# A change to a kernel

A Trainium2 kernel in Tile. Each change is traced through the code before it is run; then its result is given, and at the end why.

## The inputs

From the reference program:

~~~python
kernel_name = 'mk_pixart_seq_d1_seqx_r4_5fe24f'
~~~

The reference program's inputs, by name, type and shape:

~~~text
x: float32 [16, 256, 256]
cond_1024: float32 [16, 256]
ctx_1024: float32 [16, 256, 256]
L0_xcond_W_mod: float32 [256, 1536]
L0_xcond_b_mod: float32 [1536]
L0_xcond_W_qkv: float32 [256, 768]
L0_xcond_b_qkv: float32 [768]
L0_xcond_W_proj: float32 [256, 256]
L0_xcond_b_proj: float32 [256]
L0_xcond_W_qc: float32 [256, 256]
L0_xcond_b_qc: float32 [256]
L0_xcond_W_kvc: float32 [256, 512]
L0_xcond_b_kvc: float32 [512]
L0_xcond_W_cproj: float32 [256, 256]
L0_xcond_b_cproj: float32 [256]
L0_xcond_W_mlp1: float32 [256, 1024]
L0_xcond_b_mlp1: float32 [1024]
L0_xcond_W_mlp2: float32 [1024, 256]
L0_xcond_b_mlp2: float32 [256]
~~~

## The kernel

This version passes the check below. Parts that the changes do not touch are left out, as marked.

~~~python
from collections import defaultdict
from itertools import islice, zip_longest
from contextlib import ExitStack
import concourse.bass as bass
import concourse.tile as tile
from concourse import mybir
from concourse.masks import make_identity
from concourse._compat import with_exitstack
F32 = mybir.dt.float32
F32R = mybir.dt.float32r
AF = mybir.ActivationFunctionType
ALU = mybir.AluOpType
AX = mybir.AxisListType
P = 128
# ... lines 15 to 23 left out
):
    nc = tc.nc
    B, N, H = x.shape
# ... lines 27 to 29 left out
    NT = N // P
# ... lines 31 to 43 left out
    PE = InOrder(nc.tensor, True)
    ACT, DVE, POOL, SP = (InOrder(e, True) for e in (nc.scalar, nc.vector, nc.gpsimd, nc.sync))
    const = ctx.enter_context(tc.tile_pool(name="const", bufs=1))
    work = ctx.enter_context(tc.tile_pool(name="work", bufs=2))
    dram = ctx.enter_context(tc.tile_pool(name="dram", bufs=2, space=bass.MemoryType.DRAM))
    psum = ctx.enter_context(tc.tile_pool(name="psum", bufs=2, space=bass.MemoryType.PSUM))
    LONG, SHORT = "ga", "ring"
# ... lines 51 to 62 left out
    mxs = const.tile([P, 4, 80], F32, name="mxs")
    POOL.memset(mxs, 0.0)
    mxs = [mxs[:, i] for i in range(4)]
# ... lines 66 to 93 left out
    X = {}
    def tok(ap, b):
        return ap[b].rearrange("(t p) h -> p t h", p=P)
    def load_x(b):
        X[b] = work.tile([P, NT, H], F32, tag="x", name=f"x_{b}", bufs=6)
        SP.dma_start(X[b], tok(x, b))
    brow = const.tile([32, P], F32, name="brow")
    def stage(w_ap, c0, name, tag="pt", bufs=5, t=None, q=SP):
        if t is None:
# ... lines 103 to 109 left out
    def split(hi, lo, src, eng=POOL, hp=0):
        (DVE, POOL, ACT)[E_['HP'][hp]].tensor_copy(hi, src) if E_['HP'][hp] < 2 else ACT.copy(hi, src)
        eng.tensor_tensor(lo, src, hi, ALU.subtract)
# ... lines 113 to 128 left out
    gd = dram.tile([B, 4, H], F32, name="gd", bufs=1)
    cd = dram.tile([1, H], F32, name="cd", bufs=1)
    st = psum.tile([P, 2, 512], F32, tag="st", name="st", bufs=1)
    sp = [psum.tile([P, 512], F32, tag=f"s{i}", name=f"s{i}", bufs=1) for i in range(2)]
    spots = []
    def cols(dst, src, rhs, bias, name, stack=False, more=0.0):
        pst = st[:, len(spots) % 2, 2 * B * len(spots):]
        spots.append(name)
# ... lines 137 to 143 left out
        DVE.scalar_tensor_tensor(dst, pst[:, :n * B].rearrange("p (n b) -> p n b", b=B), more,
                                 bias.unsqueeze(2).to_broadcast([P, n, B]), ALU.add, ALU.add)
# ... lines 146 to 151 left out
    def f_load():
        X[0] = work.tile([P, NT, H], F32, tag="x", name="x_0", bufs=6)
        ACT.dma_start(X[0], tok(x, 0))
        for i, r in enumerate((BQKV, BQC)):
# ... lines 156 to 163 left out
    def f_silu():
        ACT.activation(dummy, mhalf, AF.Tanh)
        ACT.activation(th, c_sb, AF.Tanh, scale=0.5)
        DVE.scalar_tensor_tensor(th, th, 1.0, c_sb, ALU.add, ALU.mult)
# ... lines 168 to 173 left out
    def f_brow():
        pst = sp[1][:, :32]
# ... lines 176 to 190 left out
    def f_lo(i):
        w = (Wq, Wk, Wv)[i]
        if i < 2:
            POOL.tensor_tensor(chunks_of(w[1]), apart((wq, wk)[i]), chunks_of(w[0]), ALU.subtract)
        else:
            POOL.tensor_tensor(w[1], wv, w[0], ALU.subtract)
# ... lines 197 to 199 left out
    def f_mod(k):
# ... lines 201 to 205 left out
        DVE.tensor_tensor(cpT[:, 6 + k:8 + k], pst[:, :KC * B].rearrange("p (n b) -> p n b", b=B),
                          bT[:, BMOD + 6 + k:BMOD + 8 + k].unsqueeze(2).to_broadcast([P, KC, B]), ALU.add)
        if k:
            DVE.tensor_scalar(sc1[:, 1], cpT[:, 8:10], 1.0, None, ALU.add)
    def setup_rest():
        gb = work.tile([B, 2, 2, H], F32, tag="pt", name="gb", bufs=5)
        gA, bb = gb[:, 0], gb[:, 1]
# ... lines 213 to 224 left out
        POOL.tensor_tensor(gA[:, 0], gA[:, 0], bb[:, 0], ALU.add)
# ... lines 226 to 230 left out
        POOL.tensor_tensor(gA[:, 1], gA[:, 1], bb[:, 1], ALU.add)
        POOL.tensor_tensor(gA[:, 1], gA[:, 1], gA[:, 0], ALU.mult)
        SP.dma_start(gd[:, 0:2], gA)
# ... lines 234 to 240 left out
        POOL.tensor_tensor(bc, cs, bc, ALU.add)
# ... lines 242 to 246 left out
        split(Wp[0], Wp[1], wp)
        yield
        wqc, wvc = stage(W_qc, 0, "wqc_f", "c", 2), stage(W_kvc, H, "wvc_f", "x1", 6)
        split(chunks_of(Wkc[0]), chunks_of(Wkc[1]), apart(wkc))
        yield
        split(chunks_of(Wqc[0]), chunks_of(Wqc[1]), apart(wqc))
        yield
        split(Wvc[0], Wvc[1], wvc)
        yield
        split(Wcp[0], Wcp[1], wcp)
    class Box:
        pass
    def layernorm(src, name):
        o = Box()
        def stats():
            o.st = work.tile([P, NT, 6], F32, tag="bnst", bufs=4, name=f"st_{name}")
            for t in range(NT):
                DVE.bn_stats(o.st[:, t], src()[:, t])
        def rstd(power=True):
            o.mv = work.tile([P, NT, 2], F32, tag="bnmv", bufs=4, name=f"mv_{name}")
            for t in range(NT):
                DVE.bn_aggr(o.mv[:, t], o.st[:, t])
# ... lines 269 to 271 left out
        def pow():
            POOL.tensor_scalar(o.rs, o.mv[:, :, 1], EPS, None, ALU.add)
            POOL.tensor_tensor(o.rs, o.rs, mhalf, ALU.pow)
        def apply(eng=E_['LN'].get(name[0])):
            o.xn = work.tile([P, NT, H], F32, tag="xn", name=f"xn_{name}", bufs=3)
            for t in range(NT):
                if eng == "act":
                    ACT.activation(o.xn[:, t], src()[:, t], AF.Identity, bias=o.nb[:, t:t + 1],
                                   scale=o.rs[:, t:t + 1])
                elif eng == "dve":
                    DVE.tensor_scalar(o.xn[:, t], src()[:, t], o.mv[:, t, 0:1], o.rs[:, t:t + 1],
                                      ALU.subtract, ALU.mult)
                else:
                    if t == 0:
                        POOL.tensor_scalar(o.st[:, :, 0], o.mv[:, :, 0], -1.0, None, ALU.mult)
                    POOL.tensor_scalar(o.xn[:, t], src()[:, t], o.st[:, t, 0:1], o.rs[:, t:t + 1],
                                       ALU.add, ALU.mult)
        def apply_half(t, eng=POOL):
            if t == 0:
                o.xn = work.tile([P, NT, H], F32, tag="xn", name=f"xn_{name}", bufs=3)
                eng.tensor_scalar(o.xn[:, t], src()[:, t], o.mv[:, t, 0:1], o.rs[:, t:t + 1],
                                   ALU.subtract, ALU.mult)
            else:
                ACT.activation(o.xn[:, t], src()[:, t], AF.Identity, bias=o.nb[:, t:t + 1],
                               scale=o.rs[:, t:t + 1])
        def rstd_bias():
            rstd(False)
            o.nb = work.tile([P, NT], F32, tag="rstd", name=f"nb_{name}", bufs=4)
            DVE.tensor_scalar(o.nb, o.mv[:, :, 0], -1.0, None, ALU.mult)
# ... lines 301 to 303 left out
        def apply_bias():
            o.nb = work.tile([P, NT], F32, tag="rstd", name=f"nb_{name}", bufs=4)
            DVE.scalar_tensor_tensor(o.nb, o.mv[:, :, 0], -1.0, o.rs, ALU.mult, ALU.mult)
        o.apply_half, o.apply_bias = apply_half, apply_bias
        def stat(t):
            if t == 0:
                o.st = work.tile([P, NT, 6], F32, tag="bnst", bufs=4, name=f"st_{name}")
            DVE.bn_stats(o.st[:, t], src()[:, t])
        o.steps, o.pow, o.stat = [stats, rstd, apply], pow, stat
        return o
    def transposed(src, name, scale=None, pool=False):
        o = Box()
        def place(tag=SHORT):
            o.ps = ps_gen(f"psT_{name}", tag)
        def turn(fs=range(KC)):
            if len(fs) == KC:
                place()
            for f in fs:
                for t in range(NT):
                    PE.transpose(o.ps[:, f * N + t * P:f * N + (t + 1) * P],
                                 src()[:, t, f * P:(f + 1) * P], ident)
        def half(h, behind=None):
            rows = slice(64 * h, 64 * h + 64)
            for f in range(KC):
                for t in range(NT):
                    c = f * N + t * P + 64 * h
                    i = PE.transpose(o.ps[:, c:c + 64], src()[rows, t, f * P:(f + 1) * P], ident[rows, rows])
                    if behind is not None:
                        tc.add_manual_dep(i.ins, behind.ins.name, mybir.DependencyInfo(
                            mybir.DependencyClass.Sync, mybir.DependencyReason.DATA), reason="lanes of one bank")
                        behind = None
                    yield i
        o.half = half
        def high():
            hi = work.tile([P, KC, N], F32R, tag="xTh", name=f"xTh_{name}", bufs=4)
            lo = work.tile([P, KC, N], F32R, tag="xTl", name=f"xTl_{name}", bufs=4)
            o.xT = (hi, lo)
            if scale is None:
                ACT.copy(hi.rearrange("p k n -> p (k n)"), o.ps)
            else:
                for f in range(KC):
                    ACT.activation(hi[:, f], o.ps[:, f * N:(f + 1) * N], AF.Identity, scale=scale[f])
        def low():
            hi, lo = o.xT
            if scale is None:
                DVE.tensor_tensor(lo.rearrange("p k n -> p (k n)"), o.ps,
                                  hi.rearrange("p k n -> p (k n)"), ALU.subtract)
            else:
                for f in range(KC):
                    DVE.scalar_tensor_tensor(lo[:, f], o.ps[:, f * N:(f + 1) * N], scale[f],
                                             hi[:, f], ALU.mult, ALU.subtract)
        def full():
            o.y = work.tile([P, KC, N], F32, tag="y", name=f"y_{name}", bufs=1)
            if scale is None:
                ACT.copy(o.y.rearrange("p k n -> p (k n)"), o.ps)
            else:
                for f in range(KC):
                    ACT.activation(o.y[:, f], o.ps[:, f * N:(f + 1) * N], AF.Identity, scale=scale[f])
        def rest_pool():
            hi, lo = o.xT
            POOL.tensor_tensor(lo, o.y, hi, ALU.subtract)
        def low_pool():
            full()
            rest_pool()
        o.full, o.rest_pool, o.place = full, rest_pool, place
        o.parts = [turn, high, low]
        o.low_pool = low_pool
        o.turn, o.high, o.low = turn, high, low_pool if pool else low
# ... lines 372 to 386 left out
    def lane(o, half):
        rows = slice(half * 64, half * 64 + 64)
        for low in (False, True):
            for f in range(2):
                for k in range(KC):
                    for a, b in (((1, 0),) if low else ((0, 0), (0, 1))):
                        xT, W = o.src.xT, o.W
                        x_, w_ = xT[a][rows, k], W[b][rows, k]
                        if o.tok:
                            x_ = x_[:, f * P:(f + 1) * P]
                        else:
                            w_ = w_[:, f * P:(f + 1) * P]
                        i = PE.matmul(o.ps[:, f * N:(f + 1) * N], *((x_, w_) if o.tok else (w_, x_)),
                                      start=o.fresh, stop=(half == 1 and low and k == KC - 1),
                                      skip_group_check=True)
                        if half and o.behind:
                            tc.add_manual_dep(i.ins, o.behind.ins.name, mybir.DependencyInfo(
                                mybir.DependencyClass.Sync, mybir.DependencyReason.DATA), reason="lanes of one bank")
                            o.behind = None
                        o.fresh = False
                        yield i
    def begin_of(x, tag=None):
        x.ps, x.fresh, x.behind = ps_gen(f"ps_{x.name}", tag or (LONG if x.tok else SHORT)), True, None
    def side_by_side(x, y):
        return [lane(o, half) if o else iter(()) for half, o in enumerate((x, y))]
# ... lines 412 to 417 left out
    def run(steps, n=12):
        for _ in islice(steps, n):
            pass
    def to_stack(W, src, bias, dst, which, name):
# ... lines 422 to 424 left out
        def first():
            o.ps = ps_gen(f"ps_{name}", SHORT)
            mm3(o.ps[:, 0:N], W, 0, src.xT)
        def third():
            mm3(o.ps[:, N:], W, 1, src.xT)
        def second():
            third()
            high()
        def high():
            o.hi = work.tile([P, KC, N], F32R, tag="qkh", name=f"h_{name}", bufs=3)
            for f in range(KC):
                i = ACT.activation(o.hi[:, f], o.ps[:, f * N:(f + 1) * N], AF.Identity, bias=bias[f])
                if f == 0:
                    o.copied = i
        def low():
            if name == "k0":
                gap(work, 64, "gap_l")
            o.lo = work.tile([P, KC, N], F32R, tag="qkl", name=f"l_{name}", bufs=3)
            if name == "k0":
                gap(work, 192 + 128, "gap_mx")
            for f in range(KC):
                DVE.scalar_tensor_tensor(o.lo[:, f], o.ps[:, f * N:(f + 1) * N], bias[f], o.hi[:, f],
                                         ALU.add, ALU.subtract)
        def low_pool():
            o.lo = work.tile([P, KC, N], F32R, tag="qkl", name=f"l_{name}", bufs=3)
            y = work.tile([P, KC, N], F32, tag="y", name=f"y_{name}", bufs=1)
            for f in range(KC):
                ACT.activation(y[:, f], o.ps[:, f * N:(f + 1) * N], AF.Identity, bias=bias[f])
            POOL.tensor_tensor(o.lo, y, o.hi, ALU.subtract)
        def send(part, q=SP):
            row = (0, 3 - lo_row, lo_row)[part]
            q.dma_start(dst[row:row + 4 * 31 + 1:4].bitcast(F32), (o.hi if part < 2 else o.lo).bitcast(F32))
        def send_some(part, gs, q=SP):
            row, src = (0, 3 - lo_row, lo_row)[part], o.hi if part < 2 else o.lo
            for g in gs:
                q.dma_start(dst[row:row + 4 * 31 + 1:4, 2 * g:2 * g + 2].bitcast(F32),
                            src[g:g + 4 * 31 + 1:4].bitcast(F32))
# ... lines 462 to 471 stand in the diff
        o.parts = [first, second, low]
        o.third = third
        o.low_pool = low_pool
        o.high, o.low = high, low
        o.send_high = lambda: [send(part) for part in range(2)]
        o.send_low = lambda: send(2)
        o.steps = [first, second]
        return o
    def to_v(W, src, vt, name):
        o = Box()
        o.W, o.src, o.tok, o.name = W, src, True, f"v_{name}"
        def first():
            o.ps = ps_gen(f"psv_{name}", LONG)
            mm3_tok(o.ps[:, 0:H], src.xT, 0, W)
        def second():
            mm3_tok(o.ps[:, H:], src.xT, 1, W)
            keep()
        def keep():
            ACT.copy(vt[:, :, :, 0:2 * HD:2], o.ps.rearrange("p (t h i) -> p t h i", t=NT, h=NH))
        o.steps = [first, second]
        o.keep = keep
        return o
    X1 = {}
    G = {}
    X2d = dram.tile([B, N, H], F32, name="x2d", bufs=1)
    def load(u):
        if u.kind == "s":
            load_x(u.b)
        else:
            u.ct = work.tile([P, NT, H], F32, tag="c", name=f"c_{u.b}")
            SP.dma_start(u.ct, tok(ctxt, u.b))
    def bc_t(ap):
        return ap.unsqueeze(1).to_broadcast([P, NT, H])
    def build_pre(u):
        b = u.b
        if u.kind == "s":
            ln = layernorm(lambda: X[b], f"s{b}")
            u.ln = [ln]
            T = transposed(lambda: ln.xn, f"s{b}", [sc1[:, 0, f, b:b + 1] for f in range(KC)])
            u.T = [T]
            u.K = to_stack(Wk, T, [bqkv[:, 2 + f, b:b + 1] for f in range(KC)], u.k, 1, f"k{b}")
            u.Q = to_stack(Wq, T, [bqkv[:, f, b:b + 1] for f in range(KC)], u.q, 0, f"q{b}")
            u.V = to_v(Wv, T, u.v, f"s{b}")
        else:
# ... lines 516 to 520 left out
            u.T = [Tc, Tx]
            u.K = to_stack(Wkc, Tc, [bP[:, 1, 1, f:f + 1] for f in range(KC)], u.k, 1, f"kc{b}")
            u.Q = to_stack(Wqc, Tx, [bP[:, 1, 0, f:f + 1] for f in range(KC)], u.q, 0, f"qc{b}")
            u.V = to_v(Wvc, Tc, u.v, f"c{b}")
    def build_post(u):
        b, name = u.b, f"{u.kind}{u.b}"
        W = Wp if u.kind == "s" else Wcp
        o = Box()
        def begin():
            if u.kind == "c":
                return
            G[b] = work.tile([P, 2, H], F32, tag="g", name=f"g_{b}", bufs=3)
            SP.dma_start(G[b].rearrange("p a h -> p (a h)"),
                         gd[b, 0:2].rearrange("a h -> (a h)").partition_broadcast(P))
        def gate():
            if u.kind == "c":
                return
            o.xg = work.tile([P, NT, H], F32, tag="xg", name=f"xg_{b}")
            POOL.tensor_tensor(o.xg, X[b], bc_t(G[b][:, 1]), ALU.add)
# ... lines 540 to 550 left out
        def recip():
            DVE.reciprocal(o.S, o.S)
# ... lines 553 to 561 left out
        def high(eng=POOL):
            aT.xT = [work.tile([P, KC, N], F32R, tag=f"xT{c}", name=f"xT{c}_a{name}", bufs=4) for c in "hl"]
            eng.tensor_copy(aT.xT[0], o.U)
        def low(eng=POOL):
            eng.tensor_tensor(aT.xT[1], o.U, aT.xT[0], ALU.subtract)
        def proj(t, tag=SHORT):
            if t == 0:
                o.ps = ps_gen(f"psP_{name}", tag)
            mm3_tok(o.ps[:, t * H:(t + 1) * H], aT.xT, t, W)
        def end():
            t1 = work.tile([P, NT, H], F32, tag="t1", name=f"t1_{name}")
            o.t1 = t1
            ACT.copy(t1.rearrange("p t h -> p (t h)"), o.ps)
        def add():
            t1 = o.t1
            if u.kind == "s":
                POOL.tensor_tensor(t1, t1, bc_t(G[b][:, 0]), ALU.mult)
                X1[b] = work.tile([P, NT, H], F32, tag="x1", name=f"x1_{b}", bufs=6)
                POOL.tensor_tensor(X1[b], o.xg, t1, ALU.add)
            else:
                POOL.tensor_tensor(t1, t1, X1[b], ALU.add)
                o.out = t1
        def store():
            if u.kind == "c":
                SP.dma_start(tok(X2d, b), o.out)
        o.W, o.src, o.tok, o.name = W, aT, True, f"P_{name}"
        o.begin, o.gate, o.proj, o.end, o.add, o.store = begin, gate, proj, end, add, store
        o.pull, o.recip, o.spread, o.back, o.norm, o.high, o.low = pull, recip, spread, back, norm, high, low
        o.added = False
        u.post = o
    def heads(g):
        return [(par, 2 * g + j) for j in range(2) for par in range(2)]
    turn_of_s = [0]
    def s_tile(u, g, par, t, bank=None, home=sp):
        for j in range(2):
            yield PE.matmul((home[par] if home is sp else home[:, par])[:, j * N:(j + 1) * N],
                            u.q[par * 64:par * 64 + 63, 2 * g + j, t * P:(t + 1) * P],
                            u.k[par * 64:par * 64 + 63, 2 * g + j, :], start=True, stop=True)
    def maxima(u, e, par, home=sp):
        mx, a = place_of_max(u, e // 2)
        DVE.tensor_reduce(mx[:, par, a, e % 2], (home[par] if home is sp else home[:, par])
                          .rearrange("p (j n) -> p j n", j=2), AX.X, ALU.max)
    def place_of_max(u, g):
        four = lambda w: w[:, :16].rearrange("p (r a t) -> p r a t", r=2, a=4)
        if u.n == 0 and g < 4:
            return four(mxs[2 + g // 2]), slice(2 * (g % 2), 2 * (g % 2) + 2)
        if g in (1, 2):
            return four(mxs[u.n % 2]), slice(2 * g - 2, 2 * g)
        w = mxs[2 + (u.n - (g == 0)) % 2][:, :16].rearrange("p (i r a t) -> p i r a t", i=2, r=2, a=2)
        return w[:, int(g == 0)], slice(0, 2)
    def m_part(u, hf):
        pst = ps_gen(f"psm_{u.n}_{hf}", SHORT)[:16, :P]
        PE.transpose(pst, mxs[2 + hf][:, :16], ident)
# ... lines 615 to 618 left out
    def m_row(pst, *parts, late=False):
        m = work.tile([16, P], F32R, tag="m", name="m", bufs=1)
        ACT.mul(m[:pst.shape[0]], pst, -1.0)
        row, sends = 0, []
        for u, pair, n in parts:
            sends.append(lambda u=u, pair=pair, n=n, row=row: SP.dma_start(
# ... lines 625 to 629 left out
    def t_part(u, pair, par):
        for c in range(NT):
            PE.matmul(st[:, par, c * N:(c + 1) * N],
                      u.k[par * 64:par * 64 + 64, pair, c * P:(c + 1) * P],
                      u.q[par * 64:par * 64 + 64, pair, :], start=True, stop=True)
# ... lines 635 to 651 left out
    def bank_of(u, g):
        banks[u.n, g] = ps_gen(f"o_{u.n}_{g}", "gb" if g else "ga")
    def begin_o(u, g):
        if u.at_g != g:
# ... lines 656 to 658 left out
            u.po = banks[u.n, g].rearrange("p (g n) -> p g n", g=2)
    def av_part(u, g):
        if g % 2 == 0:
            begin_o(u, g)
        for c in range(NT):
            for h in range(4):
                par, pair = h // 2, 2 * g + h % 2
                PE.matmul(u.po[h * 32:(h + 1) * 32, g % 2], u.v[:, c, par * 8 + pair], u.pt[pair][:, par, c],
                          start=(c == 0), stop=(c == NT - 1), tile_position=(0, h * 32))
    def o_out(u, half):
        if True:
            if half == 0:
                u.oT = work.tile([P, 2, 2, N], F32, tag="oT", name=f"oT_{u.n}", bufs=1)
            ACT.copy(u.oT[:, half].rearrange("p g n -> p (g n)"), u.po.rearrange("p g n -> p (g n)"))
    AHEAD = 5
    seq = [("s", b) for b in range(AHEAD)]
    for b in range(B):
        if b + AHEAD < B:
            seq.append(("s", b + AHEAD))
        seq.append(("c", b))
    units = []
    for n, (kind, b) in enumerate(seq):
        u = Box()
        u.n, u.kind, u.b = n, kind, b
# ... lines 683 to 686 left out
        units.append(u)
    nu = len(units)
    M = {}
    order = [0] + list(range(2, B)) + [1]
    def mlp_load(b):
        m = M[b] = Box()
# ... lines 693 to 696 left out
    def mlp_bias(b):
        POOL.tensor_tensor(M[b].xt, M[b].xt, bc_t(cb), ALU.add)
    def mlp_stats(b):
        M[b].ln.steps[0]()
        M[b].ln.steps[1]()
    def mlp_apply(b):
        M[b].ln.steps[2]("pool" if b < 2 else "dve")
    def mlp_residual(b):
        m = M[b]
        m.g = work.tile([P, 2, H], F32, tag="g", name=f"gm_{b}", bufs=3)
        SP.dma_start(m.g.rearrange("p a h -> p (a h)"),
                     gd[b, 2:4].rearrange("a h -> (a h)").partition_broadcast(P))
        m.xg = work.tile([P, NT, H], F32, tag="xg", name=f"xmg_{b}")
        DVE.tensor_tensor(m.xg, m.xt, bc_t(m.g[:, 1]), ALU.add)
    def mlp_T(b):
        m = M[b]
        pst = m.ps = ps_gen(f"psT_m{b}", SHORT if b < 3 else LONG)
# ... lines 714 to 717 left out
    def mlp_xT(b, f):
        m = M[b]
# ... lines 720 to 722 left out
        y, (hi, lo), src = m.y, m.xT, m.ps[:, f * N:(f + 1) * N]
        DVE.tensor_scalar(y[:, f], src, sc1[:, 1, f, b:b + 1], cpT[:, 6 + f, b:b + 1], ALU.mult, ALU.add)
        if b not in E_['DV']:
            ACT.activation(hi[:, f], src, AF.Identity, bias=cpT[:, 6 + f, b:b + 1], scale=sc1[:, 1, f, b:b + 1])
        elif f == KC - 1:
            DVE.tensor_copy(hi, y)
        if f == KC - 1:
            (DVE if b else POOL).tensor_tensor(lo, y, hi, ALU.subtract)
# ... lines 731 to 737 left out
    def mlp_first(b, c, park=None):
        ph = ps_gen(f"ph_{b}_{c}", SHORT).rearrange("p (j n) -> p j n", j=2)
        for j in range(2):
            mm3(ph[:, j], W1, 2 * c + j, M[b].xT)
        if park is not None:
# ... lines 743 to 746 left out
            for j in range(2):
                f = BM1 + 2 * c + j
                if b or c == NCH - 1:
                    DVE.tensor_scalar(kept[:, j], ph[:, j], bT[:, f:f + 1], None, ALU.add)
                else:
                    ACT.activation(kept[:, j], ph[:, j], AF.Identity, bias=bT[:, f:f + 1])
            ph = kept
        M[b].h[c] = ph
    def mlp_ahead(b, c):
        ph = M[b].h.pop(c)
# ... lines 757 to 761 left out
        POOL.tensor_tensor(hl, hf, hh, ALU.subtract)
        M[b].hT[c] = (hh, hl)
        yield
    def mlp_gelu(b, c):
        if c in M[b].hT:
            return
        ph = M[b].h.pop(c)
# ... lines 769 to 771 left out
        for dst in (hf, hh):
# ... lines 773 to 775 left out
            for j in range(2):
                f = BM1 + 2 * c + j
                ACT.activation(dst[:, j], ph[:, j], AF.Gelu_apprx_tanh, bias=bT[:, f:f + 1])
        POOL.tensor_tensor(hl, hf, hh, ALU.subtract)
        M[b].hT[c] = (hh, hl)
    def mlp_second(b, c):
        m = M[b]
        hT = m.hT.pop(c)
        if c == 0:
            m.po = [(st[:, t, :H] if order.index(b) % 2 else sp[t][:, :H]) for t in range(NT)]
        for t in range(NT):
            mm3_tok(m.po[t], hT, t, [W2[0][:, 2 * c:2 * c + 2], W2[1][:, 2 * c:2 * c + 2]],
# ... lines 788 to 790 left out
        elif c == NCH - 1:
            t1 = work.tile([P, NT, H], F32, tag="t1", name=f"mt_{b}")
            for t in range(NT):
                DVE.tensor_tensor(t1[:, t], m.po[t], m.g[:, 0], ALU.mult)
            y = work.tile([P, NT, H], F32, tag="x1", name=f"y_{b}", bufs=6)
            DVE.tensor_tensor(y, m.xg, t1, ALU.add)
            SP.dma_start(tok(out, b), y)
    def mlp_last(b):
        m = M[b]
        t1 = work.tile([P, NT, H], F32, tag="t1", name=f"mt_{b}")
        y = work.tile([P, NT, H], F32, tag="x1", name=f"y_{b}", bufs=6)
        for t in range(NT):
            DVE.tensor_tensor(t1[:, t], m.po[t], m.g[:, 0], ALU.mult)
            DVE.tensor_tensor(y[:, t], m.xg[:, t], t1[:, t], ALU.add)
# ... lines 805 to 808 left out
    def mlp_w1():
        wf = []
        SP.dma_start(cb, cd[0].partition_broadcast(P))
        for j in range(4):
            wf.append(stage(W_mlp1, j * H, f"w1_{j}", "x", 6))
            yield
        for j in range(4):
            c = slice(j * H, (j + 1) * H)
            split(W1[0][:, :, c], W1[1][:, :, c], wf[j], hp=1)
            yield
    def mlp_w2():
# ... lines 820 to 825 left out
        for j in range(4):
            wf.append(work.tile([P, 2, H], F32, tag="x", name=f"w2_{j}", bufs=6))
# ... lines 828 to 833 left out
        DVE.tensor_tensor(gB[:, 0], pst[:B, :H], bb[:, 0], ALU.add)
        POOL.tensor_tensor(gB[:, 1], bb[:, 1], gB[:, 0], ALU.mult)
        SP.dma_start(gd[:, 2:4], gB)
        for j, t in enumerate(wf):
            yield
            split(W2[0][:, 2 * j:2 * j + 2], W2[1][:, 2 * j:2 * j + 2], t, hp=2)
# ... lines 840 to 842 left out
    at = defaultdict(list)
    w1, w2, rest = mlp_w1(), mlp_w2(), setup_rest()
    u0, u1 = units[:2]
    def one_rows(i, q=SP):
        for par in range(2):
            q.dma_start(qks[i][1][par * 64 + 63:par * 64 + 64].bitcast(F32), ones)
    u2 = units[2]
    word = {}
    for n, v in (("0", u0), ("1", u1), ("2", u2)):
        for c in "KQV":
            o = getattr(v, c)
            for k, f in zip("abc", o.steps):
                word[c + n + k] = f
        for k, f in zip("abc", v.ln[0].steps):
            word["L" + n + k] = f
        word["L" + n + "n"] = v.ln[0].rstd_bias
        word["L" + n + "f"] = lambda v=v: (v.ln[0].apply_bias(), v.ln[0].apply_half(0, DVE), v.ln[0].apply_half(1))
        word["L" + n + "e"] = lambda v=v: v.ln[0].steps[2]("act")
        word["T" + n + "a"] = lambda v=v: (v.T[0].turn(), v.T[0].high())
        word["T" + n + "b"] = v.T[0].low
    for n, v in (("0", u0), ("1", u1), ("2", u2)):
        word["T" + n + "t"], word["T" + n + "h"], word["T" + n + "l"] = v.T[0].parts
        word["T" + n + "p"] = v.T[0].low_pool
        for c in "KQ":
            o = getattr(v, c)
            word[c + n + "l"] = o.parts[2]
            word[c + n + "m"], word[c + n + "h"] = o.third, o.high
            word[c + n + "p"] = o.low_pool
            for q, k in enumerate("xys"):
# ... lines 872 to 876 left out
    for n in range(2):
        for i in range(16):
            word[f"s{n}.{i}"] = lambda n=n, i=i: in_turn(s_tile(units[n], i // 4, i // 2 % 2, i % 2))
# ... lines 880 to 884 left out
    for n in range(3):
        for h, c in enumerate("qk"):
            for e, q in (("", DVE), ("p", POOL)):
# ... lines 888 to 891 left out
    for n in range(40):
        word[f"b{n}"] = lambda n=n: busy(n, sp[0])
        word[f"d{n}"] = lambda n=n: busy(n, ps_gen("ps_warm", SHORT))
        word[f"c{n}"] = lambda n=n: busy(n, st[:, 1])
    for n in (2, 3, 4):
        word[f"ld{n}"] = lambda n=n: load(units[n])
    u3 = units[3]
    for k, f in zip("abpc", (u3.ln[0].steps[0], lambda: u3.ln[0].steps[1](False), u3.ln[0].pow, u3.ln[0].steps[2])):
        word["L3" + k] = f
    word["ldm"], word["cpm0"], word["cpm2"] = f_mod_load, lambda: f_mod(0), lambda: f_mod(2)
    word["M0"] = lambda: m_part(u0, 0)
    word["rest"] = lambda: next(rest, None)
    word["vone"] = lambda: [POOL.memset(v[:, :, :, 1:2 * HD:2], 1.0) for v in vts]
    for n, f in (("load", f_load), ("silu", f_silu), ("turn", f_turn), ("brow", f_brow),
                 ("scale", f_scale), ("shift", f_shift)):
        word[n] = f
    for i in range(3):
        for n, f in (("b", f_b), ("hi", f_hi), ("lo", f_lo)):
            word[n + "qkv"[i]] = lambda f=f, i=i: f(i)
    for w in E_['PRE'].split():
        word[w]()
    for p, ws in E_['SL'].items():
        at[p] += [word[w] for w in ws.split()]
    ACT.on, POOL.on, SP.on = E_['ON']
    at_end = defaultdict(list)
    def end(p, f, *a):
        at_end[p // 16 - 1, p % 16].append(lambda: f(*a))
    for b, ps in enumerate(E_['M']):
        for p, f in zip(ps, (mlp_load, mlp_bias, mlp_stats, mlp_apply, mlp_T, mlp_x0, mlp_x1)):
            end(p, f, b)
    for c, p in enumerate(E_['E']):
        end(p, mlp_first, 0, c, ((2, 0), (2, 1), ("x1", 6), (0, 0))[c])
    for c, p in enumerate(E_['H']):
        end(p, mlp_first, 1, c, (("c", 2), ("x1", 6))[c // 2])
    def unit(n):
        return units[n] if 0 <= n < nu else None
    held = {}
    def after(a, b):
# ... lines 930 to 943 stand in the diff
        at_, sides = [0.0, 0.0], [list(s) for s in sides]
        while any(sides):
            i = min((i for i in range(2) if sides[i]), key=lambda i: at_[i])
            cost, f = sides[i].pop(0)
            f()
            at_[i] += cost
    def mark(x, key):
        held[key] = SP.nop()
        after(held[key], x.last)
    def mark_half(x, o):
        if o:
            mark(x, "half")
            o.behind = held["half"]
    def maxima_of(v, e, par):
        if v:
            maxima(v, e, par)
    def staged(v, e):
        s = scores(v, e)
        return [some(s[par], 2) + do(maxima_of, v, e, par) for par in range(2)]
    def spare(n, gate=True):
        p1, _, p3 = (v and v.post for v in map(unit, (n - 1, n - 2, n - 3)))
        if p3 and not p3.added:
            p3.add()
        if p1 and gate:
            p1.gate()
# ... lines 969 to 975 stand in the diff
    def turns(bank, w):
        def one():
            m = m_half(w, bank, 1)
            held["M"] = SP.nop()
            after(held["M"], m)
# ... lines 981 to 986 stand in the diff
            in_turn(*[s_tile(v, k // 2, par, k % 2, par, home) for par in range(2)])
            if home is sp:
                for par in range(2):
                    maxima(v, k, par)
            else:
                mx, a = place_of_max(v, k // 2)
                DVE.tensor_reduce(mx[:, :, a, k % 2], st.rearrange("p r (j n) -> p r j n", j=2), AX.X, ALU.max)
            return
        cur, prev, nxt = unit(n), unit(n - 1), unit(n + 1)
        q2, q3, q4 = (v if v and v.n >= m else None
                      for v, m in zip(map(unit, (n + 2, n + 3, n + 4)), (1, 2, 3)))
        p1, p2, p3 = (v and v.post for v in map(unit, (n - 1, n - 2, n - 3)))
        alone = n > nu - 3
        lc = q4 if q4 and q4.kind == "c" else None
        ls = q4 if q4 and q4.kind == "s" else None
        lx = q3 if q3 and q3.kind == "c" else None
        late = lc and lc.b in (0, B - 1)
        shared = 6 < n < nu - 4
        first = n == 0
        PV = None if alone else q2 and q2.V if first else p2
        T0, T1 = q3 and q3.T[0], lx and lx.T[1]
        t = [Lane(t_part(cur, k, par)) for par in range(2)]
        if k in (1, 2, 3):
            s = staged(nxt, k + 1)
        elif k in (5, 6):
            s = staged(nxt, k + 1)
        elif k == 7:
            s = staged(q2, 0)
        if k == 0:
            if first:
                a, b = scores(nxt, 0)
                weave(some(a, 2), some(b, 2))
                maxima(nxt, 0, 1)
                maxima(nxt, 0, 0)
            if "m" in held:
                m_row(*held.pop("m"))
# ... lines 1023 to 1028 stand in the diff
                av_part(prev, 2)
                av_part(prev, 3)
# ... lines 1031 to 1039 stand in the diff
            if nxt:
                a, b = scores(nxt, 1)
                weave(some(a, 2), some(b, 2))
                maxima(nxt, 1, 1)
                maxima(nxt, 1, 0)
# ... lines 1045 to 1069 stand in the diff
                p1.pull_values(1)
            v = unit(n + 5)
            if v and n:
                load(v)
            if n > 6:
                cur.post.begin()
            if 3 < n < nu - 3:
                unit(n - 4).post.store()
            if q2:
                q2.K.send_low()
            if lc:
                lc.ln[0].stat(0)
            if lx:
                if lx.b in (0, B - 1):
                    lx.ln[1].steps[0]()
                lx.ln[1].steps[1]()
                lx.ln[1].steps[2]()
# ... lines 1087 to 1106 stand in the diff
                ls.ln[0].steps[0]()
            if not (q3 and q3.kind == "c"):
                spare(n)
# ... lines 1110 to 1129 stand in the diff
            if parts:
                held["m"] = (cur.po[:8 * len(parts), 1, :P], *parts)
            if prev:
                p1.recip()
                p1.spread()
        elif k == 4:
            if "m" in held:
# ... lines 1137 to 1142 stand in the diff
            weave(some(t[0], 2), some(t[1], 2))
            exp(cur, 4)
# ... lines 1145 to 1160 stand in the diff
                maxima(nxt, 5, 1)
                maxima(nxt, 5, 0)
            if q3 and q3.kind == "c":
                spare(n, not lc)
# ... lines 1165 to 1180 stand in the diff
                if l_:
                    l_.ln[0].steps[1]()
                    l_.ln[0].steps[2]()
            if prev:
                p1.back()
# ... lines 1186 to 1200 stand in the diff
                cur.post.begin()
                cur.post.pull(0)
            if not nxt:
                av_part(cur, 2)
            if p3 and not nxt:
                p3.store()
            if lx and lc:
                p1.gate()
                if not late:
                    lc.ln[1].steps[0]()
# ... lines 1211 to 1224 stand in the diff
                    p3.store()
            if late:
                p2.add()
                p2.added = True
            elif lc and not lx:
                lc.ln[1].steps[0]()
            if n == 0:
                load(unit(5))
            if n == nu - 1:
                p2.add()
                p2.store()
    for n in range(-1, nu):
        ACT.on = E_['ON'][0] or n >= nu - 1
        if n == nu - 3:
            ring[:] = "gc", "gd"
        for k in range(8):
            beat(n, k)
            for f in at[n, k]:
                f()
            if (n - nu, k) in W1P:
                next(w1, None)
            if (n - nu, k) in W2P:
                next(w2, None)
            for q in (2 * k, 2 * k + 1):
                for f in at_end[n - nu, q]:
                    f()
    last = units[-1]
    ring.append("gb")
    ACT.activation(dummy, mhalf, AF.Gelu_apprx_tanh)
    av_part(last, 3)
    o_out(last, 1)
    o, o1 = last.post, units[-2].post
    pst = iter([lambda: o.pull(1), lambda: [f(DVE) for f in (o1.norm, o1.high, o1.low)],
                lambda: (o.recip(), o.spread()), lambda: o1.proj(0, SHORT), lambda: o1.proj(1),
                lambda: (o1.end(), o1.add(), o1.store(), o.back()), lambda: None,
                o.norm, o.high, o.low, lambda: None,
                lambda: o.proj(0, SHORT), lambda: o.proj(1), lambda: (o.end(), o.add(), o.store())])
# ... lines 1262 to 1269 left out
    for i, (b, c) in enumerate(chunks):
        ACT.on = i < E_['AP']
# ... lines 1272 to 1314 left out
def kernel(**inputs):
# ... lines 1316 to 1322 left out
    for name, a in _layout(inputs).items():
        arrays[f"in_{name}_dram"] = a
        args.append(nc.dram_tensor(f"in_{name}_dram", a.shape, _mybir.dt.from_np(a.dtype), kind="ExternalInput").ap())
    for i, (shape, dtype) in enumerate(_OUTS):
        dt = _mybir.dt.from_np(_np.dtype(dtype))
        args.append(nc.dram_tensor(f"out_{i}_dram", shape, dt, kind="ExternalOutput").ap())
# ... lines 1329 to 1332 left out
~~~

## The check

Each version is built for the chip and then run in the instruction-level simulator with its race detector on. The run must end, and the outputs must be finite and agree with the reference within bounds. A version can fail by a data race, a semaphore race, a deadlock, NaN or inf, wrong values, a read of memory that it has not written, or a refusal by the build. The simulator fills memory that was never written with NaN and refuses most reads of bytes that still belong to an earlier tile. Tile gives a tile its slot at its first write; tiles of one tag take their slots in the order in which the code first writes them, while other ready work may be reordered; a deadlock over slots is found when the kernel is built.

## Change 1, to the kernel above

~~~diff
--- before.py
+++ after.py
@@ -462,10 +462,10 @@
         o.send, o.send_some = send, send_some
         def low_shared():
             o.lo = work.tile([P, KC, N], F32R, tag="qkl", name=f"l_{name}", bufs=3)
-            DVE.scalar_tensor_tensor(o.lo[:, 0], o.ps[:, 0:N], bias[0], o.hi[:, 0], ALU.add, ALU.subtract)
             y = work.tile([P, KC, N], F32, tag="y", name=f"y_{name}", bufs=1)[:, 1]
             ACT.activation(y, o.ps[:, N:], AF.Identity, bias=bias[1])
             o.y = y
+            DVE.scalar_tensor_tensor(o.lo[:, 0], o.ps[:, 0:N], bias[0], o.hi[:, 0], ALU.add, ALU.subtract)
         def low_rest():
             POOL.tensor_tensor(o.lo[:, 1], o.y, o.hi[:, 1], ALU.subtract)
         o.low_shared, o.low_rest = low_shared, low_rest
@@ -930,14 +930,15 @@
         tc.add_manual_dep(a.ins, b.ins.name, mybir.DependencyInfo(
             mybir.DependencyClass.Sync, mybir.DependencyReason.DATA), reason="lanes of one bank")
     def scores(v, e):
-        return [Lane(s_tile(v, e // 2, par, e % 2, par, sp) if v else iter(())) for par in range(2)]
+        return [Lane(s_tile(v, e // 2, par, e % 2, par, sp) if v else None) for par in range(2)]
     class Lane:
         def __init__(self, steps):
-            self.steps, self.last = steps, None
+            self.steps, self.last = steps or iter(()), None
+            self.there = steps is not None
         def step(self):
             self.last = next(self.steps, self.last)
     def some(x, n=1, cost=1.0):
-        return [(cost, x.step)] * n
+        return [(cost, x.step)] * n if x.there else []
     def do(f, *a):
         return [(0.0, lambda: f(*a))]
     def weave(*sides):
@@ -969,7 +970,7 @@
     def half_of(x, half, tag=None):
         if x and tag:
             begin_of(x, tag)
-        return Lane(lane(x, half) if x else iter(()))
+        return Lane(lane(x, half) if x else None)
     def turned(T, h):
         x = Lane(T.half(h, held["T"] if h else None))
         return some(x, 4, 0.55) + ([] if h else do(mark, x, "T"))
@@ -981,6 +982,30 @@
         def zero():
             after(m_half(w, bank, 0), held["M"])
         return [(0.55, zero)], [(0.55, one)]
+    PLAN = {
+        1: (("X2 T X6", "X7 s X3"), ("X9", "X7 s X2")),
+        2: (("r X4 k Y3 s", "X2 T s Y4"), ("r X3 k Y5 s", "X3 s Y3")),
+        3: (("Y9 M s", "Y4 M Y2 s Y2"), ("Y7 M s", "Y4 M Y2 s Y3")),
+    }
+    def lay(k, plain, t, m, parts, o):
+        sides = []
+        for h, words in enumerate(PLAN[k % 4][plain]):
+            side = []
+            for w in words.split():
+                c, c_n = w[0], int(w[1:] or 0)
+                if c in "XY":
+                    side += some(held[c][h], c_n)
+                elif c == "T":
+                    side += turned(t, h)
+                elif c == "k":
+                    side += do(mark_half, held["X"][0], o)
+                elif c == "M":
+                    side += m[h] if m else []
+                else:
+                    side += held["s"][h] if c == "r" else parts[h]
+            sides.append(side)
+        held["s"] = parts
+        weave(*sides)
     def beat(n, k):
         if n < 0:
             v, home = unit(n + 1), (st, sp)[k % 2]
@@ -1023,6 +1048,10 @@
             if q2:
                 q2.K.high()
                 q2.K.send_high()
+                if q2.kind == "c":
+                    q2.T[1].high()
+                elif shared:
+                    q2.K.low_shared()
             weave(some(t[0], 2), some(t[1], 2))
             exp(cur, 0)
             if prev:
@@ -1031,9 +1060,7 @@
             if first:
                 m_part(cur, 1)
             if q2:
-                if shared:
-                    q2.K.low_shared()
-                else:
+                if not shared or q2.kind == "c":
                     q2.K.low()
                 if q2.kind == "c":
                     q2.T[1].parts[2]()
@@ -1045,25 +1072,19 @@
             if p2:
                 p2.norm()
                 p2.high()
+            if q2 and shared and q2.kind == "s":
+                q2.K.low_rest()
+            if p2:
                 p2.low()
-            if q2 and shared:
-                q2.K.low_rest()
         elif k == 1:
             weave(some(t[0], 2), some(t[1], 2))
             exp(cur, 1)
+            held["X"] = [half_of(q2 and q2.Q, 0, "gc"), half_of(None if first else q2 and q2.V, 1)]
             if q2:
-                X = held["X"] = half_of(q2.Q, 0, "gc")
-                Y = held["Y"] = half_of(None if first else q2.V, 1)
-                if not first:
-                    q2.V.behind = q2.K.copied
-                if T0:
-                    T0.place("gd")
-                    weave(some(X, 2) + turned(T0, 0) + some(X, 6) + s[0],
-                          some(Y, 7) + s[1] + some(Y, 3))
-                else:
-                    weave(some(X, 8) + s[0], some(Y, 6) + s[1] + some(Y, 2))
-            else:
-                weave(s[0], s[1])
+                q2.V.behind = None if first else q2.K.copied
+            if T0:
+                T0.place("gd")
+            lay(k, not T0, T0, None, s, None)
             if prev:
                 o_out(prev, 1)
                 p1.pull_sums(1)
@@ -1087,20 +1108,10 @@
         elif k == 2:
             weave(some(t[0], 2), some(t[1], 2))
             exp(cur, 2)
-            if q2:
-                X, Y = held["X"], held["Y"]
-                X2 = held["X2"] = half_of(PV, 0, "gb")
-                Y2 = held["Y2"] = half_of(q2.Q, 1)
-                q0 = some(X, 4) + do(mark_half, X, q2.Q)
-                if T0:
-                    weave(q0 + some(X2, 4) + s[0],
-                          some(Y, 2) + turned(T0, 1) + s[1] + some(Y2, 4))
-                else:
-                    weave(q0 + some(X2, 4) + s[0], some(Y, 4) + s[1] + some(Y2, 4))
-                if not first:
-                    q2.V.keep()
-            else:
-                weave(s[0], s[1])
+            held["Y"] = [half_of(PV, 0, "gb"), half_of(q2 and q2.Q, 1)]
+            lay(k, not T0, T0, None, s, q2 and q2.Q)
+            if q2 and not first:
+                q2.V.keep()
             if lc:
                 lc.ln[0].stat(1)
             if ls:
@@ -1110,20 +1121,12 @@
         elif k == 3:
             weave(some(t[0], 2), some(t[1], 2))
             exp(cur, 3)
-            if q3:
-                q3.T[0].high()
-                if q3.kind == "c" and n < nu - 4:
-                    q3.T[0].full()
             parts = [(cur, 6, 2)] * (n > 0) + [(nxt, 0, 2)] * bool(nxt)
             w = mxs[2 + n % 2][:, 8 * (n == 0):]
             bank_of(cur, 0)
             begin_o(cur, 0)
-            M0, M1 = turns(cur.po[:, 1, :P], w) if parts else ([], [])
-            if q2:
-                X2, Y2 = held["X2"], held["Y2"]
-                weave(some(X2, 8) + s[0] + M0, some(Y2, 6) + M1 + s[1] + some(Y2, 2))
-            else:
-                weave(s[0] + M0, M1 + s[1])
+            m = turns(cur.po[:, 1, :P], w) if parts else None
+            lay(k, not T0, None, m, s, None)
             if alone and p2:
                 p2.proj(0)
                 p2.proj(1)
@@ -1137,6 +1140,9 @@
                 m_row(*held.pop("m"))
             if alone and p2:
                 p2.end()
+            if q3:
+                q3.T[0].high()
+                q3.T[0].parts[2]()
             if q2:
                 q2.Q.high()
                 q2.Q.send_high()
@@ -1145,16 +1151,8 @@
             av_part(cur, 0)
             av_part(cur, 1)
             if q2:
-                if shared and q3.kind == "s":
-                    q2.Q.low_shared()
-                    q2.Q.low_rest()
-                else:
-                    q2.Q.low()
+                q2.Q.low()
                 q2.Q.send_low()
-            if q3 and q3.kind == "c" and n < nu - 4:
-                q3.T[0].rest_pool()
-            elif q3:
-                q3.T[0].parts[2]()
             if nxt:
                 a, b = scores(nxt, 5)
                 weave(some(a, 2), some(b, 2))
@@ -1165,16 +1163,12 @@
         elif k == 5:
             weave(some(t[0], 2), some(t[1], 2))
             exp(cur, 5)
-            X = held["X"] = half_of(q3 and q3.K, 0, "gc" if q3 else None)
-            if PV and PV.ps is not None:
+            held["X"] = [half_of(q3 and q3.K, 0, "gc"), half_of(PV, 1)]
+            if PV:
                 PV.behind = q2.Q.copied
-            Y = held["Y"] = half_of(PV, 1)
             if T1:
                 T1.place("gd")
-                weave(some(X, 2) + turned(T1, 0) + some(X, 6) + s[0],
-                      some(Y, 7) + s[1] + some(Y, 3))
-            else:
-                weave(some(X, 8) + s[0], some(Y, 6) + s[1] + some(Y, 2))
+            lay(k, not T1, T1, None, s, None)
             o_out(cur, 0)
             cur.post.pull(0) if n >= 7 else None
             for l_ in (lc, ls):
@@ -1186,15 +1180,8 @@
         elif k == 6:
             weave(some(t[0], 2), some(t[1], 2))
             exp(cur, 6)
-            X, Y = held["X"], held["Y"]
-            X2 = held["X2"] = half_of(q3 and q3.V, 0, "ga" if q3 else None)
-            Y2 = held["Y2"] = half_of(q3 and q3.K, 1)
-            k0 = some(X, 4) + do(mark_half, X, q3 and q3.K)
-            if T1:
-                weave(k0 + some(X2, 4) + s[0],
-                      some(Y, 2) + turned(T1, 1) + s[1] + some(Y2, 4))
-            else:
-                weave(k0 + some(X2, 4) + s[0], some(Y, 4) + s[1] + some(Y2, 4))
+            held["Y"] = [half_of(q3 and q3.V, 0, "ga"), half_of(q3 and q3.K, 1)]
+            lay(k, not T1, T1, None, s, q3 and q3.K)
             if PV:
                 q2.V.keep() if first else p2.end()
             if n < 7:
@@ -1211,14 +1198,11 @@
         elif k == 7:
             weave(some(t[0], 2), some(t[1], 2))
             exp(cur, 7)
-            if T1:
-                T1.high()
             if nxt:
                 bank_of(cur, 2)
                 begin_o(cur, 2)
-            X2, Y2 = held["X2"], held["Y2"]
-            M0, M1 = turns(cur.po[:, 1, :P], mxs[nxt.n % 2]) if nxt else ([], [])
-            weave(some(X2, 8) + s[0] + M0, some(Y2, 6) + M1 + s[1] + some(Y2, 2))
+            m = turns(cur.po[:, 1, :P], mxs[nxt.n % 2]) if nxt else None
+            lay(k, not T1, None, m, s, None)
             if nxt:
                 held["m"] = (cur.po[:16, 1, :P], (nxt, 2, 4))
                 if p3 and n > nu - 5:
~~~

### Trace

1. Hunks in order.
 - `low_shared`: the ACT write of `y` (tag "y", one buffer) now precedes the DVE write of `o.lo[:, 0]`.
 - `scores`, `half_of`, `Lane`, `some`: an absent lane now gives an empty list instead of `n` costed no-op entries.
 - `PLAN` and `lay`: the side lists of `weave` come from a table. Side 0 defers its score tile to the next beat (`r`).
 - k=0: `q2.T[1].high()` and `low_shared` come before `exp(cur, 0)`. `low_rest` comes before `p2.low()`.
 - k=1,2,3 and 5,6,7: lanes sit in `held["X"]` and `held["Y"]`, woven by `lay`. PSUM tags are "gc", "gd", "gb", "ga".
 - k=4: the T[0] copies run there through `parts[2]`, and `full`/`rest_pool` go.

2. `low_shared`. The DVE instruction reads `o.ps[:, 0:N]` and `o.hi[:, 0]`. The ACT instruction reads `o.ps[:, N:]` and writes `y`. Neither output feeds the other, and `low_rest` still reads `o.y` after both. The swap changes no data and closes.

3. Lane step counts. `lane` yields, per half, 2*2*2 = 8 high steps plus 2*2*1 = 4 low steps, 12 in all.
 - With T: side 0 X is 2+6, then 4. Side 1 X is 7+3, then 2. Side 0 Y is 3+9. Side 1 Y is 4, then 4+2+2.
 - Plain: X is 9+3 on side 0 and 7+2+3 on side 1. Y is 5+7 on side 0 and 3+4+2+3 on side 1.
 Each is 12. The `plain` argument is the same over k=1..3 (`T0`) and k=5..7 (`T1`). No matmul is lost.

4. T[1] copies. `T1.place("gd")` runs at k=5, the halves run at k=5 and 6, and `high` now runs at the next unit's k=0, when that unit is `q2`. `q2.T[1].parts[2]()` follows in the same beat. The next `place("gd")` is at k=1, and `q2.Q` first reads `T[1].xT` at k=1. The order holds on the printed lines.

5. T[0] copies. They move to k=4, ahead of the K lane of k=5 that reads `xT`, and ahead of `T1.place("gd")`. This closes too.

6. The deferred score: beat 1 stores `held["s"] = parts`, and beat 2 begins side 0 with `held["s"][0]`. That fills `sp[0]` with e=2 and reduces it before the e=3 tile at the side's end. The reduction finishes before `M` in k=7 needs e=2..5. Closed.

7. What orders the two halves of one output bank? `x_, w_ = xT[a][rows, k], W[b][rows, k]` puts half 0 on rows 0-63 and half 1 on rows 64-127, while both write `o.ps[:, f * N:(f + 1) * N]`. For the Q and K banks the protection is `mark_half`: `held[key] = SP.nop()`, `after(held[key], x.last)`, then `o.behind = held["half"]`. The first half-1 step turns `o.behind` into a Sync dependency. `begin_of` sets `behind` to None, so a half-1 step traced before `k` carries no such dependency. Does `weave` always run `k` before side 1's first Y?

8. Middle trip, all lanes present, with T: side 0 reaches `k` at 2 + 4 = 6.0. Side 1 reaches Y at 2 + 4*0.55 + 2 = 6.2. `k` is first. Plain: `k` is at 2 + 3 = 5.0 and Y at 3 + 2 = 5.0, and `min` gives a tie to side 0. It holds there also, narrowly.

9. First trip, n=0, k=2. At k=1, `half_of(None if first else q2 and q2.V, 1)` makes `held["X"][1]` a lane with `there` False. `T0` is unit 3's T[0], so the words are "r X4 k Y3 s" and "X2 T s Y4". On side 1, X2 is now an empty list. By hand:
 - side 0: r at 0 and 1, X at 2, 3, 4 and 5, k at 6;
 - side 1: T at 0, 0.55, 1.1 and 1.65, s at 2.2 and 3.2, Y at 4.2 and 5.2.
 The first Y (half 1 of unit 2's Q, rows 64-127) is traced at 4.2, just after the third X of the beat and before the fourth at 5. The second Y at 5.2 is also before `k`. Both have `behind` None, and both write the "gc" bank that half 0 is still accumulating in. The old no-op steps cost 2.0 and kept Y behind the mark.

10. Does the PE queue order cover this? The Trainium skill's PSUM page says that TensorE writes from different row tiles into the same bank and quadrant at one time raise a collision, or silently give wrong sums in small cases, and that software must synchronise them. The TensorE page says that matmuls on different row groups run concurrently, about 4 ns apart in start, so issue order does not separate them. Tile's bank tracking gives two TensorE instructions queue order only, which does not suffice across row tiles. The body of `InOrder` is left out, but the code's explicit Sync edges labelled "lanes of one bank" are the printed protection, and here it is missed.

11. n=1, k=6: `PV` is `p2`, which is None, so `held["X"][1]` is absent. Unit 4 is "s", so the words are plain: "r X3 k Y5 s" and "X3 s Y3". Side 0 reaches `k` at 5. Side 1 reaches Y at 2.0, so three half-1 matmuls of unit 4's K precede the mark. The fault repeats.

12. `turns`: `one` on side 1 must set `held["M"]` before `zero` on side 0 reads it. With full lanes `zero` is at 9 or 7 and `one` at 4. At n=1, k=3 the `PV` lane is absent, so Y9 is empty and `zero` runs at 0 with the `held["M"]` of unit 0. `one` follows at 4 with no edge to this `zero`. No KeyError arises, since n=0 set the key, but the two transpose halves in one bank lose their ordering. The body of `m_half` is partly left out.

13. A cycle? After the late mark at n=0, the third Y waits on the nop, which waits on half 0's last matmul, already earlier in the queue. No deadlock follows. Shapes are unchanged and no read ahead of its write shows in these lines, so a build refusal or an unwritten read looks unlikely.

14. Weighing: the first fault met is n=0, k=2, fixed by the trace order on every build. Half-1 matmuls of unit 2's Q share a bank with half-0 matmuls without a semaphore edge. Steps 11 and 12 repeat it. The race detector should meet the unordered bank access first. The forecast is a data race in PSUM.

Verdict before the run: it fails with a data race (chance of passing: 6 in 100).

### Result

The version failed with a data race.

~~~text
PsumBankConflict: PSUM bank conflict (core 0): PE WRITE(ps_q2_577) and the earlier PE WRITE(ps_q2_577) both use PSUM bank 5, partitions 0-31, and nothing orders them: the earlier instruction is PE instruction #225 and engine PE is only synchronized with PE instructions through #204. PSUM collision: two Tensor Engine matmuls from different row tiles (stationary operands at SBUF partitions 0 and 64, tiling mode 64x128) write the same PSUM bank quadrant (partitions 0-127 and 0-127) without ordering. The PE array runs different row tiles of one tiling mode concurrently; on trn2 this is NRT error 1004 (PSUM_COLLISION) at 4 or more fp32 columns per matmul and silently wrong sums at 1-2 columns.
Prior Instruction I-616 :  PE Matmult out=[dt.float32@ps_q2_577_set+256:[[512, 128], [1, 256]]] in=[dt.float32r@xTl_s2_409_set:[[512, 64], [1, 256]], dt.float32r@wself_86_set+128:[[4128, 64], [1, 128]]] start_tensor_calc=False stop_tensor_calc=False tile_size=(64, 128) tile_position=(0, 0) 
Current Instruction I-618 :  PE Matmult out=[dt.float32@ps_q2_577_set:[[512, 128], [1, 256]]] in=[dt.float32r@xTh_s2_408_set+32768:[[512, 64], [1, 256]], dt.float32r@wself_86_set+264192:[[4128, 64], [1, 128]]] start_tensor_calc=False stop_tensor_calc=False tile_size=(64, 128) tile_position=(64, 0) 
~~~

## Trying a fix

Step 9 found this fault: at n=0, k=2 the absent lane adds no cost, so half 1 of `ps_q2` (I-618, position (64, 0)) precedes `k`, while half 0 (I-616, position (0, 0)) still writes bank 5. Restoring absent-lane costs in `some` also mends steps 11 and 12.

~~~diff
--- before.py
+++ after.py
@@ -935,9 +935,8 @@
         def __init__(self, steps):
             self.steps, self.last = steps or iter(()), None
-            self.there = steps is not None
         def step(self):
             self.last = next(self.steps, self.last)
     def some(x, n=1, cost=1.0):
-        return [(cost, x.step)] * n if x.there else []
+        return [(cost, x.step)] * n
     def do(f, *a):
         return [(0.0, lambda: f(*a))]
~~~

With full costs `k` is traced at 6.0 against 6.2 for the first half-1 step, or at 5.0 in a tie that goes to side 0. `one` comes at 4, before `zero` at 7 or 9. Every trip then has the order of a full trip, and absent lanes only step empty iterators. The remaining risk is a fault this one hid, such as another race or a read of unwritten memory later in the run. The printed order shows none. Chance of passing: 80 in 100.

The patched version passed the check.

The run confirms the patch on every trip of the check, steps 11 and 12's included; the patched version was not run on a chip. It cures the fault: `k` is again traced before the first half-1 step, which picks up its Sync edge. It gives up only the empty lists for absent lanes; `PLAN`, `lay` and the moved copies stay. Hunks were not tested singly.

## Why change 1 failed

The deciding rule is on the Trainium skill's PSUM page: TensorE writes from different row tiles of one tiling mode into one bank and quadrant need software synchronisation. At n=0, k=2 two parts of the change meet: the deferred score moves the mark from 4.0 to 6.0, and the empty list for the absent lane moves the first half-1 step from 6.2 to 4.2. By these costs either part alone would leave the mark first, and the step would receive the Sync edge.

A chip would be harmed: the page and the message agree on error 1004 at 4 or more columns, and these matmuls write 256.

The trace in hindsight. The forecast was right. Step 9 decided it: its times 4.2, 5 and 6 place Y just after the third X of the beat. Step 10 supplied the row-tile rule.

The last sentence of step 9 does not hold: in the old code the mark stood at 4.0, so the first half-1 step would have followed it even at 4.2, without the no-op steps. A remark in step 12 does not hold either: it calls the body of `m_half` partly left out, but no line of it is printed.

The result settles the doubt about queue order for this pair. Steps 11 and 12 name repeats that the stopped run did not reach. By the printed code, the patched version has neither. At n=1, k=6 its three empty steps put Y at 5, a tie that side 0's `k` wins. At n=1, k=3 nine empty steps put `zero` at 9, behind `one` at 4. Step 12's overlap rests partly on the body of `m_half`.

To carry over. When steps are removed from or moved within a cost-driven interleaving, empty placeholder steps included, recount every trip with absent lanes, first and last, and check that each mark is still traced before the step that must pick up its Sync edge. For TensorE row tiles of one tiling mode sharing a PSUM bank and quadrant, queue order does not replace that edge.
